# A change to a kernel

A Trainium2 kernel in raw Bass. Each change is traced through the code before it is run; then its result is given, and at the end why.

## The inputs

From the reference program:

~~~python
kernel_name = 'mk_gnn_ffn_d2_gnn_r16_7dde6c'
~~~

The reference program's inputs, by name, type and shape:

~~~text
x: float32 [3125, 256]
src: int32 [103125]
dst: int32 [103125]
edge_attr_8: float32 [103125, 8]
L0_gnn_W: float32 [256, 256]
L0_gnn_a_left: float32 [8, 32]
L0_gnn_a_right: float32 [8, 32]
L0_ffn_gate_w: float32 [256, 16]
L0_ffn_gate_b: float32 [16]
L0_ffn_w1: float32 [16, 256, 512]
L0_ffn_w2: float32 [16, 256, 512]
L0_ffn_w3: float32 [16, 512, 256]
L1_gnn_W1: float32 [256, 256]
L1_gnn_as1: float32 [256]
L1_gnn_ad1: float32 [256]
L1_gnn_b1: float32 [256]
L1_gnn_W2: float32 [256, 256]
L1_gnn_as2: float32 [256]
L1_gnn_ad2: float32 [256]
L1_gnn_b2: float32 [256]
L1_gnn_W3: float32 [256, 256]
L1_gnn_as3: float32 [256]
L1_gnn_ad3: float32 [256]
L1_gnn_b3: float32 [256]
L1_ffn_attention_mask: float32 [8, 1, 1, 256]
L1_ffn_wr: float32 [256, 1]
L1_ffn_br: float32 [1]
L1_ffn_w1: float32 [256, 1024]
L1_ffn_b1: float32 [1024]
L1_ffn_w2: float32 [1024, 256]
L1_ffn_b2: float32 [256]
~~~

## The kernel

This version passes the check below. Parts that the changes do not touch are left out, as marked.

~~~python
import numpy as np
import concourse.bass as bass
from concourse import mybir
from contextlib import ExitStack
F32 = mybir.dt.float32
BF16 = mybir.dt.bfloat16
I32 = mybir.dt.int32
ALU = mybir.AluOpType
ACT = mybir.ActivationFunctionType
AX = mybir.AxisListType
P = 128
N = 3125
D = 256
E = 103125
HEADS, CH = 8, 32
NB = -(-N // P)
NP = NB * P
DL = 16
SA, SC = 8, 392
NS = SA * SC
assert NS >= N and DL * SA == P
WIN = NP // DL
# ... lines 23 to 25 left out
ET = -(-E // P)
EC = -(-ET // P)
GROUP = 6
ECOL = ET + GROUP
SLOPE = 0.2
PAD = 4000.0
BIG = 1024.0
NEG = -1.0e30
WQ, WPQ = 2, WIN // 2
HG = P // CH
PASSES = HEADS // HG
FULL = N // P
PART = 5
NPART = NB // PART
EXTRA = N - FULL * P
# ... lines 41 to 52 left out
class Chain:
    def __init__(self, eng, sem, base=0):
        self.eng, self.sem, self.base, self.n = eng, sem, base, 0
    def __call__(self, ins):
        ins.then_inc(self.sem, 1)
        self.n += 1
        return ins
    def wait(self):
        self.eng.wait_ge(self.sem, self.base + self.n)
@phase
def edges_nodes_phase(nc, g, src, dst, x_in, w, a_l, a_r, hx, spare):
    with ExitStack() as ctx:
        sb = lambda n, s, d=F32: ctx.enter_context(nc.sbuf_tensor(n, s, d))
        sem = lambda n: new_semaphore(nc, g, n)
# ... lines 67 to 79 left out
        rows = sb("rows", [1, 4, WIN])
        zero = sb("zero_row", [1, WIN])
        psT = [ctx.enter_context(nc.psum_tensor(f"psT{i}", [P, 512], F32)) for i in range(2)]
        s_pad, s_in, s_ci, s_f, s_T, s_Tc, s_mm, s_mmd, s_mmb, s_v, s_w, s_wd, s_wr = (
            sem(n) for n in ("s_pad", "s_in", "s_ci", "s_f", "s_T", "s_Tc", "s_mm", "s_mmd", "s_mmb", "s_v",
                             "s_w", "s_wd", "s_wr"))
# ... lines 86 to 88 left out
        R = D + 2 * HEADS
# ... lines 90 to 97 left out
        st = sb("p0_st", [P, NB, 6])
        mv = sb("p0_mv", [P, NB, 2])
        rs = sb("p0_rs", [P, 2, NB])
        xT = sb("p0_xT", [P, 2, 2, P])
        wn = sb("p0_wn", [P, 2, D])
        wT = sb("p0_wT", [P, 2, D])
        A = sb("p0_A", [P, 2, 2 * HEADS])
        wx = sb("p0_wx", [P, 2, R])
        le = sb("p0_le", [P, HEADS * NB])
        lr = sb("p0_lr", [LR, 2, NL, P])
        psX = [ctx.enter_context(nc.psum_tensor(f"p0_x{i}", [P, 512], F32)) for i in range(2)]
        psH = [ctx.enter_context(nc.psum_tensor(f"p0_h{i}", [P, 512], F32)) for i in range(2)]
        psW = [ctx.enter_context(nc.psum_tensor(f"p0_w{i}", [P, 512], F32)) for i in range(2)]
        (s_xpad, s_st, s_mv, s_sq, s_rs, s_n, s_xT, s_xc, s_h, s_hc, s_wn, s_wT, s_wTc, s_z, s_a, s_wa, s_wx, s_le, s_l, s_lc,
         s_el) = (sem(f"p0_{n}") for n in ("s_xpad", "s_st", "s_mv", "s_sq", "s_rs", "s_n", "s_xT", "s_xc", "s_h", "s_hc",
                                           "s_wn", "s_wT", "s_wTc", "s_z", "s_a", "s_wa", "s_wx", "s_le", "s_l", "s_lc", "s_el"))
# ... lines 114 to 182 left out
                    nc.tensor.transpose(psT[n % 2][:, 0:r], ef[0:r, k, q, :], g["ident"][0:r, 0:r]).then_inc(s_T, 1)
# ... lines 184 to 186 left out
                    last = nc.tensor.transpose(psW[k][:, m * P:(m + 1) * P], wn[:, m, k * P:(k + 1) * P], g["ident"][:, :])
# ... lines 188 to 200 left out
                    last = nc.tensor.transpose(psX[b % 2][:, k * P:(k + 1) * P], x[:, b, k * P:(k + 1) * P], g["ident"][:, :])
# ... lines 202 to 217 left out
                nc.tensor.transpose(psW[j % 2][0:LR, 0:P], le[:, j * LR:(j + 1) * LR], g["ident"][:, :]).then_inc(s_l, 1)
# ... lines 219 to 276 left out
            def normalise(p):
                part = slice(p * PART, (p + 1) * PART)
                dve.wait_ge(s_x[p], 16 if p < NPART - 1 else 32)
                for b in range(p * PART, (p + 1) * PART):
                    cs(nc.vector.bn_stats(st[:, b, :], x[:, b, :]))
                cs.wait()
                for b in range(p * PART, (p + 1) * PART):
                    cs(nc.vector.bn_aggr(mv[:, b, :], st[:, b, :]))
                cs.wait()
                nc.vector.tensor_scalar(rs[:, 0, part], mv[:, part, 1], 1e-5, None, ALU.add).then_inc(s_mv, 1)
                dve.wait_ge(s_sq, p + 1)
                nc.vector.reciprocal(rs[:, 1, part], rs[:, 1, part]).then_inc(s_rs, 1)
                dve.wait_ge(s_rs, p + 1)
                for b in range(p * PART, (p + 1) * PART):
                    nc.vector.tensor_scalar(x[:, b, :], x[:, b, :], mv[:, b, 0:1], rs[:, 1, b:b + 1],
                                            ALU.subtract, ALU.mult).then_inc(s_n, 1)
# ... lines 293 to 368 left out
def adjacency_phase(nc, g, el, mask):
    with ExitStack() as ctx:
        sb = lambda n, s, d=F32: ctx.enter_context(nc.sbuf_tensor(n, s, d))
        sem = lambda n: new_semaphore(nc, g, n)
# ... lines 373 to 391 left out
        ps = [ctx.enter_context(nc.psum_tensor(f"cnt{i}", [P, 512], F32)) for i in range(4)]
        pm = [ctx.enter_context(nc.psum_tensor(f"maskrow{i}", [P, 512], F32)) for i in range(OUT)]
        s_k, s_c, s_st, s_oh, s_used, s_xst, s_xoh, s_xused, s_log, s_sum, s_maskD, s_maskA = (
            sem(n) for n in ("s_k", "s_c", "s_stage", "s_onehots", "s_used", "s_xstage", "s_xonehots", "s_xused",
                             "s_log", "s_summed", "s_mask_by_vector", "s_mask_by_scalar"))
# ... lines 397 to 424 left out
            nc.vector.tensor_scalar(minus[:, :], g["ident"][:, :], -1.0, None, ALU.mult).then_inc(s_k, 1)
            nc.vector.tensor_copy(identb[:, :], g["ident"][:, :]).then_inc(s_k, 1)
# ... lines 427 to 527 left out
        def _(act):
# ... lines 529 to 545 left out
            for w in range(WIN):
# ... lines 547 to 549 left out
                nc.scalar.activation(miss[:, w % ROWS, :], ps[w % 4][:, 0:SC], ACT.Relu, bias=b_neg[:, :],
                                     scale=NEG).then_inc(s_log, 1)
# ... lines 552 to 564 left out
        def _(sp):
            for j in range(ROWS):
                sp.sem_inc(s_out[j], 16)
            for w in range(WIN):
                s_copied, already = copied(w)
                sp.wait_ge(s_copied, already + (1 if by_vector(w) else OUT - 1))
# ... lines 571 to 579 stand in the diff
DROP_Q = 15
DROP_R = (N - L1_LOOPS) // DROP_Q
assert DROP_R * DROP_Q == N - L1_LOOPS and DROP_R <= P
@phase
def node_phase(nc, g, name, xt, x_in=None, y=None, y_in=None, x_out=None, xn_out=None, xn_store=None,
               gelu=False, layernorm=True, x_tile=None, gate=None, s_kept=None):
    with ExitStack() as ctx:
        sb = lambda n, s, d=F32: ctx.enter_context(nc.sbuf_tensor(f"{name}_{n}", s, d))
        sem = lambda n: new_semaphore(nc, g, f"{name}_{n}")
        ps = [ctx.enter_context(nc.psum_tensor(f"{name}_ps{i}", [P, 512], F32)) for i in range(4)]
        s_gelu, s_pad, s_sum, s_c, s_mv, s_sq, s_n, s_T, s_xt, s_out = (
            sem(n) for n in ("s_gelu", "s_pad", "s_sum", "s_c", "s_mv", "s_sq", "s_n", "s_T", "s_xt", "s_out"))
        s_in = [sem(f"s_in{i}") for i in range(NPART)]
        s_yin = [sem(f"s_yin{i}") for i in range(NPART)]
        if layernorm:
            x = x_tile if x_tile is not None else sb("x", [P, NB, D])
            xn = xn_out if xn_out is not None else sb("xn", [P, NB, D])
            st = sb("st", [P, NB, 6])
            mv = sb("mv", [P, NB, 2])
            rs = sb("rs", [P, 4, NB])
        else:
            xn = y
        if gate is not None:
            gate_dram, gw, logits = gate
# ... lines 604 to 635 left out
        def _(dve):
            c = Chain(dve, s_c)
            def add(p):
                part = slice(p * PART, (p + 1) * PART)
                dve.wait_ge(s_in[p], 16 if p < NPART - 1 else 32)
                if y is not None:
                    if y_in is not None:
                        dve.wait_ge(s_yin[p], 16)
                    if gelu:
                        dve.wait_ge(s_gelu, p + 1)
                    nc.vector.tensor_tensor(x[:, part, :], x[:, part, :], y[:, part, :], ALU.add).then_inc(s_sum, 1)
# ... lines 647 to 661 left out
            def normalise(p):
                part = slice(p * PART, (p + 1) * PART)
                dve.wait_ge(s_sq, p + 1)
                step(nc.vector.reciprocal(rs[:, 1, part], rs[:, 1, part]))
                for b in range(p * PART, (p + 1) * PART):
                    nc.vector.tensor_scalar(xn[:, b, :], x[:, b, :], mv[:, b, 0:1], rs[:, 1, b:b + 1],
                                            ALU.subtract, ALU.mult).then_inc(s_n, 1)
            if layernorm:
                nc.vector.memset(x[:, FULL, :], 0.0).then_inc(s_pad, 1)
                add(0)
# ... lines 672 to 682 stand in the diff
                    nc.vector.tensor_copy(xt[:, :, b * P:(b + 1) * P],
                                          ps[b % 4][:, 0:2 * P].rearrange("p (k n) -> p k n", k=2)).then_inc(s_xt, 1)
# ... lines 685 to 733 left out
def heads_phase(nc, g, hx, el, mask, y_dram):
    with ExitStack() as ctx:
        sb = lambda n, s, d=F32: ctx.enter_context(nc.sbuf_tensor(f"hd_{n}", s, d))
        sem = lambda n: new_semaphore(nc, g, f"hd_{n}")
# ... lines 738 to 743 left out
        spare = sb("spare", [1, 1])
# ... lines 745 to 752 left out
        s_lk, s_nm, s_ex, s_T, s_ev, s_mm, s_sum, s_rd, s_y, s_oT, s_yT, s_fold, s_lin, s_lexp, s_lone, s_lln, s_lneg, s_lout, s_lkept = (
            sem(n) for n in names)
# ... lines 755 to 832 left out
            nc.vector.tensor_reduce(fold[:, :], g["ident"][:, :].rearrange("p (j c) -> p c j", c=CH), AX.X,
                                    ALU.add).then_inc(s_fold, 1)
# ... lines 835 to 881 left out
        def _(pe):
# ... lines 883 to 892 left out
                    last = nc.tensor.transpose(psT[gi % 2][0:r, t * P:(t + 1) * P], sc[:, u % 3, c0:c0 + r], g["ident"][:, :])
# ... lines 894 to 920 left out
# ... lines 921 to 959 stand in the diff
                sp.dma_start(x[:, b:b + full, :],
                             x_in[b * P:(b + full) * P, :].rearrange("(b p) f -> p b f", p=P)).then_inc(s_in[p], 16)
                if full < PART:
                    sp.wait_ge(s_pad, 1)
                    sp.dma_start(x[0:EXTRA, FULL, :], x_in[FULL * P:N, :]).then_inc(s_in[p], 16)
# ... lines 965 to 967 left out
        def _(dve):
# ... lines 969 to 998 left out
            def normalise(b):
                nc.vector.tensor_scalar(x[:, b, :], x[:, b, :], mv[:, b, 0:1], rs[:, 1, b:b + 1],
                                        ALU.subtract, ALU.mult).then_inc(s_n, 1)
# ... lines 1002 to 1028 left out
            copy_h(NB - 1)
# ... lines 1030 to 1045 stand in the diff
            def second_root(group, n):
                act.wait_ge(s_mv, n)
                nc.scalar.activation(rs[:, 3, group], rs[:, 2, group], ACT.Sqrt, scale=float(D)).then_inc(s_sq, 1)
            def copy_x(b):
                act.wait_ge(s_xT, b + 1)
# ... lines 1051 to 1054 left out
            def copy_el(b):
                act.wait_ge(s_e, b + 1)
                w = min(P, NS - b * P)
                e = psE[b % 2][:, 0:w]
# ... lines 1059 to 1069 stand in the diff
                if b == first.stop - 1:
# ... lines 1071 to 1074 left out
            for b in range(NB - 3, NB):
# ... lines 1076 to 1097 stand in the diff
                    pe.wait_ge(s_xc, b - 1)
                for k in range(2):
                    last = nc.tensor.transpose(psX[b % 2][:, k * P:(k + 1) * P], x[:, b, k * P:(k + 1) * P], g["ident"][:, :])
                last.then_inc(s_xT, 1)
# ... lines 1102 to 1112 left out
                nc.tensor.matmul(psE[b % 2][:, 0:P], hx[:, b, D + 1:R1].broadcast_to([P, P]), g["ident"][:, :],
                                 start=True, stop=True).then_inc(s_e, 1)
            for b in range(NB + 2):
# ... lines 1116 to 1118 left out
                    project(b - 1)
# ... lines 1120 to 1126 stand in the diff
        sc = sb("scores", [P, 3, NS])
        pT = sb("probsT", [P, 2, 7 * P])
        yb = sb("y", [P, 2, D])
# ... lines 1130 to 1136 left out
        spare = sb("spare", [1, 1])
        psT = [ctx.enter_context(nc.psum_tensor(f"ly_psT{i}", [P, 1024], F32)) for i in range(2)]
        psO = [ctx.enter_context(nc.psum_tensor(f"ly_psO{i}", [P, 512], F32)) for i in range(2)]
        psX = ctx.enter_context(nc.psum_tensor("ly_psX", [P, 512], F32))
        psH = ctx.enter_context(nc.psum_tensor("ly_psH", [P, 512], F32))
        names = ("s_bias", "s_leaky", "s_nm", "s_has", "s_exp", "s_turned", "s_copied", "s_products", "s_sum", "s_rden",
                 "s_y", "s_gelu", "s_xT", "s_xc", "s_h", "s_hc", "s_e", "s_ec", "s_leaky_part", "s_nm_part")
# ... lines 1144 to 1149 stand in the diff
        EARLY = NB - 2
        @block.sync
        def _(sp):
            for l in range(LAYERS):
                sp.dma_start(bb[:, l, :], a[f"L1_gnn_b{l + 1}"].rearrange("(o n) -> o n", o=1).broadcast_to([P, D])).then_inc(s_bias, 16)
            for B in range(2, BLOCKS):
# ... lines 1156 to 1161 stand in the diff
                l, b, c = B // NB, B % NB, B % 3
# ... lines 1163 to 1170 left out
                nc.vector.tensor_tensor_reduce(out=sc[:, c, :], in0=sc[:, c, :], in1=mask[:, B % 2, :],
                                               scale=1.0, scalar=3.0e38, op0=ALU.add, op1=ALU.min,
# ... lines 1173 to 1227 left out
            def copy_el(B):
                l, b = B // NB, B % NB
                w = min(P, NS - b * P)
                dve.wait_ge(s_e, B + 1)
# ... lines 1232 to 1246 stand in the diff
                        first_maxima(l + 1, 0)
                    if following and b >= 1:
# ... lines 1249 to 1253 left out
                if following:
                    copy_el(B0 + NB - 2)
                    copy_x(B0 + NB - 1)
# ... lines 1257 to 1262 stand in the diff
                c = B % 3
# ... lines 1264 to 1269 left out
            def copy_out(B, gi):
# ... lines 1271 to 1274 left out
                w = TG[gi] * P
# ... lines 1276 to 1282 stand in the diff
                exps(B0, 0)
                exps(B0, 1)
                for b in range(NB):
                    for gi in range(4):
# ... lines 1287 to 1296 stand in the diff
                B, gi = n // 4, n % 4
# ... lines 1298 to 1304 left out
                    last = nc.tensor.transpose(psT[gi % 2][0:r, t * P:(t + 1) * P], sc[:, B % 3, c0:c0 + r], g["ident"][:, :])
# ... lines 1306 to 1323 left out
                    last = nc.tensor.transpose(psX[:, k * P:(k + 1) * P], yb[:, B % 2, k * P:(k + 1) * P], g["ident"][:, :])
# ... lines 1325 to 1333 left out
            def spread_el(B):
                l, b = B // NB, B % NB
                pe.wait_ge(s_hc, B + 1)
                if B:
# ... lines 1338 to 1343 stand in the diff
                transposes(B0 * 4)
                for b in range(NB):
                    for gi in range(4):
# ... lines 1347 to 1350 left out
                        if following and gi == 0 and b >= 2:
                            spread_el(B0 + b - 2)
                        if following and gi == 2 and b >= 1:
# ... lines 1354 to 1364 stand in the diff
HALF = CT * P // 2
assert NCH * CT == NB and HALF <= 512
HB = HID // P
NT = (2 * N + XE * (P - 1)) // P
# ... lines 1369 to 1375 stand in the diff
        gb = sb("gate_b", [P, XE])
        lg = sb("logits", [P, NB, XE])
# ... lines 1378 to 1388 left out
        before = sb("before", [P, P])
# ... lines 1390 to 1408 left out
        psv = ctx.enter_context(nc.psum_tensor("rt_ps_inverse", [P, 512], F32))
        back = sb("slot_source", [P, 3, NT])
# ... lines 1411 to 1416 stand in the diff
            sem(n) for n in ("s_in", "s_io", "s_c", "s_z", "s_e", "s_one", "s_hot", "s_rank", "s_zero", "s_clear",
                             "s_selectors", "s_inverse"))
        block = ctx.enter_context(nc.Block())
        rows = lambda b: P if b < FULL else EXTRA
        IOTAS = 9
        @block.sync
        def _(sp):
            sp.dma_start(gb[:, :], a["L0_ffn_gate_b"].rearrange("(o n) -> o n", o=1).broadcast_to([P, XE])).then_inc(s_in, 16)
            sp.wait_ge(s_zero, 1)
            for rows_ in spare:
                sp.dma_start(rows_[NP:NP + P, :], zero[:, :]).then_inc(s_clear, 16)
            sp.dma_start(dv[:, :], g["diag_dram"][L1_LOOPS:N].rearrange("(r q) -> r q", q=DROP_Q)).then_inc(s_din, 16)
# ... lines 1429 to 1434 stand in the diff
            sp.wait_ge(s_clear, 16 * len(spare))
# ... lines 1436 to 1454 left out
        def _(pe):
            pe.wait_ge(s_hot, 1)
            pe.wait_ge(s_io, IOTAS)
            for o, w in ((psw, before), (pst, ones)):
                nc.tensor.matmul(o[:, 0:FULL * XE], w[:, :], hot[:, 2, 0:FULL, :].rearrange("p b e -> p (b e)"),
                                 start=True, stop=True)
# ... lines 1461 to 1466 stand in the diff
                    r = rows(b)
# ... lines 1468 to 1471 left out
        @block.scalar
# ... lines 1473 to 1478 stand in the diff
            wide = lambda v: v.rearrange("p (b o) -> p b o", o=1).broadcast_to([P, NB, XE])
            blocks = lambda p: p[:, 0:NB * XE].rearrange("p (b e) -> p b e", b=NB)
# ... lines 1481 to 1551 left out
            step(nc.vector.tensor_scalar(back[:, 0, :], back[:, 0, :], -1.0, 1.0, ALU.mult, ALU.add))
# ... lines 1553 to 1559 stand in the diff
        x = tile("x", [P, NB, D])
        xn = tile("xn", [P, NB, D])
        logits = ctx.enter_context(nc.psum_tensor("rn_ps_logits", [P, 512], F32))
        with ExitStack() as first:
            xt = first.enter_context(nc.sbuf_tensor("xt1", [P, 2, NP], F32))
            y = first.enter_context(nc.sbuf_tensor("y1", [P, NB, D], F32))
# ... lines 1566 to 1572 stand in the diff
        sb = lambda n, s, d=F32: ctx.enter_context(nc.sbuf_tensor(f"moe_{n}", s, d))
        sem = lambda n: new_semaphore(nc, g, f"moe_{n}")
        WS = XE // 2
# ... lines 1576 to 1584 left out
        s_w = [sem(f"s_w12_{i}") for i in range(WS)]
        s_x = [sem(f"s_x{i}") for i in range(2)]
        s_st = sem("s_added")
        s_xt, s_xc, s_h1, s_h2, s_sil, s_hid, s_o, s_y = (
# ... lines 1589 to 1591 left out
        ident = g["ident"]
# ... lines 1593 to 1692 left out
MB = MH // P
# ... lines 1694 to 1700 stand in the diff
        w1 = sb("w1", [P, 2, MH])
# ... lines 1702 to 1709 stand in the diff
        low = sb("low", [P, P])
# ... lines 1711 to 1713 left out
        hid = sb("hidden", [P, 2, MB, CT * P])
# ... lines 1715 to 1741 stand in the diff
                sp.dma_start(out[b * P:(b + n) * P, :].rearrange("(b p) f -> p b f", p=P), res[:, b:b + n, :]).then_inc(s_st, 16)
            sp.dma_start(out[FULL * P:N, :], res[0:EXTRA, FULL, :]).then_inc(s_st, 16)
            sp.wait_ge(s_st, 16 * (NPART + 1))
        @block.gpsimd
# ... lines 1746 to 1761 stand in the diff
                for k in range(2):
                    last = nc.tensor.matmul(psw[c % 2][:, 0:WCOLS], wr[:, k:k + 1].broadcast_to([P, P]),
                                            xt[:, k, c * WCOLS:(c + 1) * WCOLS], start=k == 0, stop=k == 1)
                last.then_inc(s_w, 1)
# ... lines 1766 to 1790 left out
                    outputs(c - 1)
# ... lines 1792 to 1798 stand in the diff
                                     bias=br[:, :]).then_inc(s_row, 1)
            act.wait_ge(s_in, 64)
# ... lines 1801 to 1817 left out
            outputs(NCH - 1)
# ... lines 1819 to 1825 stand in the diff
                dve.wait_ge(s_row, ((b + 1) * P - 1) // WCOLS + 1)
                nc.vector.scalar_tensor_tensor(spread[:, b, :], row[:, b * P:(b + 1) * P], 1.0, g["ident"][:, :],
# ... lines 1828 to 1834 stand in the diff
                if b:
                    c(nc.vector.tensor_scalar(junk[:, 0:b * P], row[:, 0:b * P], mine, None, ALU.is_ge, ALU.add,
# ... lines 1837 to 1846 left out
                c.wait()
            for i in range(1, 4):
                c(nc.vector.tensor_tensor(cnt[:, 0, :], cnt[:, 0, :], cnt[:, i, :], ALU.add))
# ... lines 1850 to 1856 stand in the diff
                    dve.wait_ge(s_y2, o - 1)
                nc.vector.tensor_tensor(tmp[:, o % 2, :], ff[:, o, :], b2[:, :], ALU.add).then_inc(s_y1, 1)
                dve.wait_ge(s_y1, o + 1)
                nc.vector.scalar_tensor_tensor(res[:, o, :], tmp[:, o % 2, :], ws[:, o:o + 1], res[:, o, :],
                                               ALU.mult, ALU.add).then_inc(s_y2, 1)
def program(nc, a, out):
    g = {"semaphores": []}
    with ExitStack() as ctx:
        sb = lambda n, s, d=F32: ctx.enter_context(nc.sbuf_tensor(n, s, d))
        dram = lambda n, s: nc.dram_tensor(n, s, F32).ap()
# ... lines 1867 to 1869 left out
        g["el_dram"] = dram("el_dram", [HEADS, NP])
        g["el_slope_dram"] = dram("el_slope_dram", [HEADS, NP])
# ... lines 1872 to 1878 stand in the diff
            sbh = lambda n, sh: s.enter_context(nc.sbuf_tensor(n, sh, F32))
            hx = sbh("hx0", [P, NB, D + 2 * HEADS])
            el = sbh("el_heads", [P, HG, 2, NS])
            mask = sbh("mask_heads", [P, 2, NS])
            with ExitStack() as early:
# ... lines 1884 to 1890 left out
                adjacency_phase(nc, g, el, mask)
            heads_phase(nc, g, hx, el, mask, y_dram)
# ... lines 1893 to 1915 stand in the diff
# ... lines 1916 to 1929 left out
~~~

## The check

Each version is built for the chip and then run in the instruction-level simulator with its race detector on. The run must end, and the outputs must be finite and agree with the reference within bounds. A version can fail by a data race, a semaphore race, a deadlock, NaN or inf, wrong values, a read of memory that it has not written, or a refusal by the build. The simulator fills memory that was never written with NaN and refuses most reads of bytes that still belong to an earlier tile.

## Change 1, to the kernel above

~~~diff
--- before.py
+++ after.py
@@ -571,9 +571,6 @@
                 sp.dma_start(view[w], logc[:, w % ROWS, :]).then_inc(s_out[w % ROWS], 16)
             for j in range(ROWS):
                 sp.wait_ge(s_out[j], 16 * (WIN // ROWS) + 16)
-def load_nodes(eng, tile, rows, sem):
-    eng.dma_start(tile[:, 0:FULL, :], rows[0:FULL * P, :].rearrange("(b p) f -> p b f", p=P)).then_inc(sem, 16)
-    eng.dma_start(tile[0:N - FULL * P, FULL, :], rows[FULL * P:N, :]).then_inc(sem, 16)
 def store_nodes(eng, tile, rows, sem):
     eng.dma_start(rows[0:FULL * P, :].rearrange("(b p) f -> p b f", p=P), tile[:, 0:FULL, :]).then_inc(sem, 16)
     eng.dma_start(rows[FULL * P:N, :], tile[0:N - FULL * P, FULL, :]).then_inc(sem, 16)
@@ -672,11 +669,12 @@
                 for p in range(NPART):
                     stats(p)
                     deviation(p)
-                    if p:
-                        normalise(p - 1)
+                    if y_in is not None:
+                        normalise(p)
                     if p + 1 < NPART:
                         add(p + 1)
-                normalise(NPART - 1)
+                    if y_in is None:
+                        normalise(p)
             if not layernorm:
                 for b in range(NB):
                     dve.wait_ge(s_T, b + 1)
@@ -921,39 +919,28 @@
             transpose_sums(BLOCKS - 1)
 R1 = D + 2
 LAYERS = 3
+LAST_GROUPS = (5, 10, 15, 20, 23, NB)
 @phase
-def node_project_phase(nc, g, x_in, wx, hx, el, mask, a):
+def node_project_phase(nc, g, x_in, x, wx, hx, el, mask):
     with ExitStack() as ctx:
         sb = lambda n, s, d=F32: ctx.enter_context(nc.sbuf_tensor(f"np_{n}", s, d))
         sem = lambda n: new_semaphore(nc, g, f"np_{n}")
-        x = sb("x", [P, NB, D])
         st = sb("st", [P, NB, 6])
         mv = sb("mv", [P, NB, 2])
         rs = sb("rs", [P, 4, NB])
         xT = sb("xT", [P, 2, 2, P])
-        av = sb("a", [P, LAYERS, 2, 2])
-        wT = sb("wT", [P, 2, D])
         psX = [ctx.enter_context(nc.psum_tensor(f"np_x{i}", [P, 512], F32)) for i in range(2)]
         psH = [ctx.enter_context(nc.psum_tensor(f"np_h{i}", [P, 512], F32)) for i in range(2)]
-        psW = [ctx.enter_context(nc.psum_tensor(f"np_w{i}", [P, 512], F32)) for i in range(2)]
         psE = [ctx.enter_context(nc.psum_tensor(f"np_e{i}", [P, 512], F32)) for i in range(2)]
-        names = ("s_pad", "s_c", "s_mv", "s_sqrt", "s_n", "s_xT", "s_xc", "s_h", "s_hc", "s_e", "s_ec",
-                 "s_wT", "s_wTc", "s_wa", "s_wx")
-        (s_pad, s_c, s_mv, s_sq, s_n, s_xT, s_xc, s_h, s_hc, s_e, s_ec, s_wT, s_wTc, s_wa, s_wx) = (
+        names = ("s_pad", "s_c", "s_mv", "s_sqrt", "s_n", "s_xT", "s_xc", "s_h", "s_hc", "s_e", "s_ec")
+        (s_pad, s_c, s_mv, s_sq, s_n, s_xT, s_xc, s_h, s_hc, s_e, s_ec) = (
             sem(n) for n in names)
-        s_w = [sem(f"s_w{l}") for l in range(LAYERS)]
-        s_a = [sem(f"s_a{l}") for l in range(LAYERS)]
         s_in = [sem(f"s_in{i}") for i in range(NPART)]
         s_first_masks = sem("s_first_masks")
         block = ctx.enter_context(nc.Block())
         GROUPS = (slice(0, 2 * PART), slice(2 * PART, NB))
         @block.sync
         def _(sp):
-            for l in range(LAYERS):
-                sp.dma_start(wx[l][:, :, 0:D], a[f"L1_gnn_W{l + 1}"].rearrange("(k p) n -> p k n", p=P)).then_inc(s_w[l], 16)
-                for i, n in enumerate(("as", "ad")):
-                    sp.dma_start(av[:, l, :, i:i + 1], a[f"L1_gnn_{n}{l + 1}"].rearrange("(k p o) -> p k o", p=P, o=1),
-                                 allow_slow_non_contiguous=True).then_inc(s_a[l], 16)
             for p in range(NPART):
                 b = p * PART
                 full = min(PART, FULL - b)
@@ -1030,16 +1017,6 @@
             dve.wait_ge(s_first_masks, 32)
         @block.scalar
         def _(act):
-            def weights(l):
-                for k in range(2):
-                    act.wait_ge(s_wT, 2 * l + k + 1)
-                    if l:
-                        act.wait_ge(s_wa, 2 * l)
-                    nc.scalar.activation(wT[:, k, :], psW[k][:, 0:D], ACT.Copy).then_inc(s_wTc, 1)
-                for k in range(2):
-                    act.wait_ge(s_wa, 2 * l + k + 1)
-                    nc.scalar.activation(wx[l][:, k, D:D + 1], psW[k][:, D + 1:D + 2], ACT.Copy, scale=1.0 - SLOPE).then_inc(s_wx, 1)
-                    nc.scalar.activation(wx[l][:, k, D + 1:R1], psW[k][:, D:D + 1], ACT.Copy, scale=-1.0).then_inc(s_wx, 1)
             def root(group, n):
                 act.wait_ge(s_mv, n)
                 nc.scalar.activation(rs[:, 1, group], rs[:, 0, group], ACT.Sqrt).then_inc(s_sq, 1)
@@ -1059,11 +1036,8 @@
                 nc.scalar.activation(el[:, 0, b * P:b * P + w], e, ACT.Copy)
                 nc.scalar.activation(el[:, 1, b * P:b * P + w], e, ACT.Copy, scale=SLOPE).then_inc(s_ec, 1)
             first, second = GROUPS
-            weights(0)
-            weights(1)
             root(first, 1)
             second_root(first, 2)
-            weights(2)
             for b in range(NB):
                 if b == first.stop - 2:
                     root(second, 3)
@@ -1076,22 +1050,6 @@
                 copy_el(b)
         @block.tensor
         def _(pe):
-            for l in range(LAYERS):
-                pe.wait_ge(s_w[l], 16)
-                if l:
-                    pe.wait_ge(s_wx, 4 * l)
-                for k in range(2):
-                    for m in range(2):
-                        last = nc.tensor.transpose(psW[k][:, m * P:(m + 1) * P], wx[l][:, m, k * P:(k + 1) * P], g["ident"][:, :])
-                    last.then_inc(s_wT, 1)
-                pe.wait_ge(s_wTc, 2 * l + 2)
-                pe.wait_ge(s_a[l], 32)
-                for k in range(2):
-                    for m in range(2):
-                        last = nc.tensor.matmul(psW[k][:, D:D + 2], wT[:, m, k * P:(k + 1) * P], av[:, l, m, :],
-                                                start=m == 0, stop=m == 1)
-                    last.then_inc(s_wa, 1)
-            pe.wait_ge(s_wx, 4)
             def transpose_x(b):
                 pe.wait_ge(s_n, b + 1)
                 if b >= 2:
@@ -1120,7 +1078,7 @@
                 if b >= 2:
                     spread_el(b - 2)
 @phase
-def layers_phase(nc, g, wx, hx, el, mask, y_last, a):
+def layers_phase(nc, g, wx, hx, el, mask, y_last, x1, x, xt, wr, br, a):
     with ExitStack() as ctx:
         sb = lambda n, s, d=F32: ctx.enter_context(nc.sbuf_tensor(f"ly_{n}", s, d))
         sem = lambda n: new_semaphore(nc, g, f"ly_{n}")
@@ -1144,6 +1102,19 @@
         (s_bias, s_lk, s_nm, s_has, s_ex, s_T, s_ev, s_mm, s_sum, s_rd, s_y, s_g, s_xT, s_xc, s_h, s_hc, s_e, s_ec, s_lkp, s_nmp) = (
             sem(n) for n in names)
         s_mask = [sem(f"s_mask{i}") for i in range(2)]
+        st = sb("st", [P, NB, 6])
+        mv = sb("mv", [P, NB, 2])
+        rs = sb("rs", [P, 2, NB])
+        s_xpad, s_x1, s_c, s_add, s_mv, s_sq, s_n, s_nT, s_xt, s_wr = (
+            sem(n) for n in ("s_x1_padded", "s_x1", "s_c", "s_added", "s_variance", "s_deviation", "s_normalised",
+                             "s_normalised_T", "s_xt", "s_router_w"))
+        ends = [min(e, NB) for e in LAST_GROUPS]
+        group_of = lambda e: range(ends[ends.index(e) - 1] if e != ends[0] else 0, e)
+        def turned_in(b):
+            queue = [m for e in ends for m in group_of(e) if e + 2 <= b]
+            before = [m for e in ends for m in group_of(e) if e + 2 <= b - 1]
+            done = min(4 * max(0, b - 1 - (ends[0] + 1)), len(before)) if b > ends[0] + 2 else 0
+            return queue[done:done + 4]
         block = ctx.enter_context(nc.Block())
         halves = (slice(0, CUT), slice(CUT, NS))
         BLOCKS = LAYERS * NB
@@ -1156,6 +1127,14 @@
                 sp.wait_ge(s_nm, B - 1)
                 b = B % NB
                 sp.dma_start(mask[:, B % 2, :], g["mask_dram"][b * P:(b + 1) * P, :]).then_inc(s_mask[B % 2], 16)
+                if B == (LAYERS - 1) * NB + 1:
+                    sp.dma_start(wr[:, :], a["L1_ffn_wr"].rearrange("(k p) o -> p (k o)", p=P),
+                                 allow_slow_non_contiguous=True).then_inc(s_wr, 16)
+                    sp.dma_start(br[:, :], a["L1_ffn_br"].rearrange("(o n) -> o n", o=1).broadcast_to([P, 1])).then_inc(s_wr, 16)
+                    sp.wait_ge(s_xpad, 1)
+                    sp.dma_start(x[:, 0:FULL, :], x1[0:FULL * P, :].rearrange("(b p) f -> p b f", p=P)).then_inc(s_x1, 16)
+                    sp.dma_start(x[0:EXTRA, FULL, :], x1[FULL * P:N, :]).then_inc(s_x1, 16)
+            sp.wait_ge(s_wr, 32)
         @block.vector
         def _(dve):
             def maxima(B):
@@ -1232,15 +1211,60 @@
                 e = psX[:, 2 * P:2 * P + w]
                 nc.vector.tensor_copy(el[1 - l % 2][:, 0, b * P:b * P + w], e)
                 nc.vector.tensor_scalar(el[1 - l % 2][:, 1, b * P:b * P + w], e, SLOPE, None, ALU.mult).then_inc(s_ec, 1)
+            c = Chain(dve, s_c)
+            def add(b):
+                if b == 0:
+                    dve.wait_ge(s_x1, 32)
+                dve.wait_ge(s_g, (LAYERS - 1) * NB + b + 1)
+                nc.vector.tensor_tensor(x[:, b, :], x[:, b, :], y_last[:, b, :], ALU.add).then_inc(s_add, 1)
+                dve.wait_ge(s_add, b + 1)
+                c(nc.vector.bn_stats(st[:, b, :], x[:, b, :]))
+                c.wait()
+                c(nc.vector.bn_aggr(mv[:, b, :], st[:, b, :]))
+            def variance(group):
+                blocks = slice(group.start, group.stop)
+                c.wait()
+                nc.vector.tensor_scalar(rs[:, 0, blocks], mv[:, blocks, 1], 1e-5, None, ALU.add).then_inc(s_mv, 1)
+            def normalise(group, n):
+                blocks = slice(group.start, group.stop)
+                dve.wait_ge(s_sq, n)
+                c(nc.vector.reciprocal(rs[:, 1, blocks], rs[:, 1, blocks]))
+                c.wait()
+                for b in group:
+                    nc.vector.tensor_scalar(y_last[:, b, :], x[:, b, :], mv[:, b, 0:1], rs[:, 1, b:b + 1],
+                                            ALU.subtract, ALU.mult).then_inc(s_n, 1)
+            def sum_rows(group):
+                dve.wait_ge(s_n, group.stop)
+                for b in group:
+                    c(nc.vector.tensor_tensor(x[:, b, :], x[:, b, :], y_last[:, b, :], ALU.add))
+            def copy_turned(b):
+                dve.wait_ge(s_nT, b + 1)
+                nc.vector.tensor_copy(xt[:, :, b * P:(b + 1) * P],
+                                      (psX, psH)[b % 2][:, b // 2 % 2 * 2 * P:(b // 2 % 2 + 1) * 2 * P].rearrange("p (k n) -> p k n", k=2)).then_inc(s_xt, 1)
+            def finish(b):
+                if b >= 1:
+                    add(b - 1)
+                if b in ends:
+                    variance(group_of(b))
+                if b - 1 in ends:
+                    e = b - 1
+                    normalise(group_of(e), ends.index(e) + 1)
+                    sum_rows(group_of(e))
+                for m in turned_in(b):
+                    copy_turned(m)
             for l in range(LAYERS):
                 following = l < LAYERS - 1
                 B0 = l * NB
                 if l == 0:
                     maxima(B0)
                 maxima(B0 + 1)
+                if not following:
+                    nc.vector.memset(x[:, FULL, :], 0.0).then_inc(s_xpad, 1)
                 for b in range(NB):
                     if b + 2 < NB:
                         maxima(B0 + b + 2)
+                    if not following:
+                        finish(b)
                     if following and b >= 2:
                         copy_el(B0 + b - 2)
                     if following and b == NB - 1:
@@ -1257,6 +1281,18 @@
                     copy_h(B0 + NB - 1)
                     copy_el(B0 + NB - 1)
                     first_maxima(l + 1, 1)
+            add(NB - 1)
+            variance(group_of(NB))
+            if NB - 1 in ends:
+                normalise(group_of(NB - 1), len(ends) - 1)
+            normalise(group_of(NB), len(ends))
+            late = [m for b in range(NB, 2 * NB) for m in turned_in(b)]
+            for m in late:
+                copy_turned(m)
+            if NB - 1 in ends:
+                sum_rows(group_of(NB - 1))
+            sum_rows(group_of(NB))
+            c.wait()
         @block.scalar
         def _(act):
             def exps(B, j):
@@ -1276,7 +1312,13 @@
                 nc.scalar.activation(pT[:, gi % 2, 0:w], psT[gi % 2][:, 0:w], ACT.Copy).then_inc(s_ev, 1)
             def gelu(B):
                 act.wait_ge(s_y, B + 1)
-                nc.scalar.activation(yb[:, B % 2, :], yb[:, B % 2, :], ACT.Gelu).then_inc(s_g, 1)
+                row = yb[:, B % 2, :] if B // NB < LAYERS - 1 else y_last[:, B % NB, :]
+                nc.scalar.activation(row, row, ACT.Gelu).then_inc(s_g, 1)
+            def root(e):
+                group = group_of(e)
+                blocks = slice(group.start, group.stop)
+                act.wait_ge(s_mv, ends.index(e) + 1)
+                nc.scalar.activation(rs[:, 1, blocks], rs[:, 0, blocks], ACT.Sqrt).then_inc(s_sq, 1)
             for l in range(LAYERS):
                 following = l < LAYERS - 1
                 B0 = l * NB
@@ -1287,10 +1329,12 @@
                         copy_out(B0 + b, gi)
                         if gi % 2 == 1 and b + 1 < NB:
                             exps(B0 + b + 1, gi // 2)
-                        if gi == 1 and following and b >= 1:
+                        if gi == 1 and b >= 1:
                             gelu(B0 + b - 1)
-                if following:
-                    gelu(B0 + NB - 1)
+                        if gi == 3 and not following and b in ends:
+                            root(b)
+                gelu(B0 + NB - 1)
+            root(NB)
         @block.tensor
         def _(pe):
             def transposes(n):
@@ -1338,6 +1382,16 @@
                     pe.wait_ge(s_ec, B)
                 nc.tensor.matmul(psX[:, 2 * P:3 * P], hx[1 - l % 2][:, b, D + 1:R1].broadcast_to([P, P]), g["ident"][:, :],
                                  start=True, stop=True).then_inc(s_e, 1)
+            def turn_back(m):
+                if m < 4:
+                    pe.wait_ge(s_ec, (LAYERS - 1) * NB)
+                else:
+                    pe.wait_ge(s_xt, m - 3)
+                pe.wait_ge(s_n, m + 1)
+                for k in range(2):
+                    at = m // 2 % 2 * 2 * P + k * P
+                    last = nc.tensor.transpose((psX, psH)[m % 2][:, at:at + P], y_last[:, m, k * P:(k + 1) * P], g["ident"][:, :])
+                last.then_inc(s_nT, 1)
             for l in range(LAYERS):
                 following = l < LAYERS - 1
                 B0 = l * NB
@@ -1354,11 +1408,16 @@
                             transpose_x(B0 + b - 1)
                         if following and gi == 3 and b >= 1:
                             project(B0 + b - 1)
+                        if not following and gi < len(turned_in(b)):
+                            turn_back(turned_in(b)[gi])
                 if following:
                     spread_el(B0 + NB - 2)
                     transpose_x(B0 + NB - 1)
                     project(B0 + NB - 1)
                     spread_el(B0 + NB - 1)
+            for b in range(NB, 2 * NB):
+                for m in turned_in(b):
+                    turn_back(m)
 XE, HID = 16, 512
 CT = 5
 NCH = NB // CT
@@ -1369,7 +1428,7 @@
 assert NT % 2 == 0
 NPAIR = NT // 2
 @phase
-def router_phase(nc, g, ps, xn_rows, s_kept, n_kept, tok, wgt, tile_e, spare, w3, a):
+def router_phase(nc, g, ps, xn_rows, s_kept, n_kept, tok, wgt, tile_e, spare, w3, wx, a):
     with ExitStack() as ctx:
         sb = lambda n, s, d=F32: ctx.enter_context(nc.sbuf_tensor(f"rt_{n}", s, d))
         sem = lambda n: new_semaphore(nc, g, f"rt_{n}")
@@ -1411,6 +1470,12 @@
         dv = ctx.enter_context(nc.sbuf_tensor("rt_loops", [DROP_R, DROP_Q], F32))
         s_din, s_dout = sem("s_diagonal_in"), sem("s_diagonal_out")
         s_w3 = sem("s_w3")
+        av = sb("a", [P, LAYERS, 2, 2])
+        wT = sb("wT", [P, 2, D])
+        psW = [ctx.enter_context(nc.psum_tensor(f"rt_w{i}", [P, 512], F32)) for i in range(2)]
+        s_wT, s_wTc, s_wa, s_wx = (sem(n) for n in ("s_wT", "s_wTc", "s_wa", "s_wx"))
+        s_w = [sem(f"s_w{l}") for l in range(LAYERS)]
+        s_a = [sem(f"s_a{l}") for l in range(LAYERS)]
         psw = ctx.enter_context(nc.psum_tensor("rt_ps_within", [P, 512], F32))
         pst = ctx.enter_context(nc.psum_tensor("rt_ps_total", [P, 512], F32))
         s_in, s_io, s_c, s_z, s_e, s_one, s_hot, s_rank, s_zero, s_clear, s_sel, s_inv = (
@@ -1429,6 +1494,11 @@
             sp.wait_ge(s_din, 16)
             sp.dma_start(diagonal(g, L1_LOOPS, DROP_R, DROP_Q), dv[:, :].rearrange("p (q o) -> p q o", o=1),
                          allow_slow_non_contiguous=True).then_inc(s_dout, 16)
+            for l in range(LAYERS):
+                sp.dma_start(wx[l][:, :, 0:D], a[f"L1_gnn_W{l + 1}"].rearrange("(k p) n -> p k n", p=P)).then_inc(s_w[l], 16)
+                for i, n in enumerate(("as", "ad")):
+                    sp.dma_start(av[:, l, :, i:i + 1], a[f"L1_gnn_{n}{l + 1}"].rearrange("(k p o) -> p k o", p=P, o=1),
+                                 allow_slow_non_contiguous=True).then_inc(s_a[l], 16)
             for e in range(XE):
                 sp.dma_start(w3[:, e], a["L0_ffn_w3"][e, :, :].rearrange("(k p) n -> p k n", p=P)).then_inc(s_w3, 16)
             sp.wait_ge(s_kept, n_kept)
@@ -1461,6 +1531,21 @@
                 last = nc.tensor.matmul(o[:, FULL * XE:NB * XE], w[0:EXTRA, :], hot[0:EXTRA, 2, FULL, :],
                                         start=True, stop=True)
             last.then_inc(s_rank, 1)
+            for l in range(LAYERS):
+                pe.wait_ge(s_w[l], 16)
+                if l:
+                    pe.wait_ge(s_wx, 4 * l)
+                for k in range(2):
+                    for m in range(2):
+                        last = nc.tensor.transpose(psW[k][:, m * P:(m + 1) * P], wx[l][:, m, k * P:(k + 1) * P], g["ident"][:, :])
+                    last.then_inc(s_wT, 1)
+                pe.wait_ge(s_wTc, 2 * l + 2)
+                pe.wait_ge(s_a[l], 32)
+                for k in range(2):
+                    for m in range(2):
+                        last = nc.tensor.matmul(psW[k][:, D:D + 2], wT[:, m, k * P:(k + 1) * P], av[:, l, m, :],
+                                                start=m == 0, stop=m == 1)
+                    last.then_inc(s_wa, 1)
             for i in range(2):
                 pe.wait_ge(s_sel, i + 1)
                 for b in range(NB):
@@ -1473,6 +1558,18 @@
         def _(act):
             act.wait_ge(s_z, 1)
             nc.scalar.activation(lg[:, :, :], lg[:, :, :], ACT.Exp).then_inc(s_e, 1)
+            def weights(l):
+                for k in range(2):
+                    act.wait_ge(s_wT, 2 * l + k + 1)
+                    if l:
+                        act.wait_ge(s_wa, 2 * l)
+                    nc.scalar.activation(wT[:, k, :], psW[k][:, 0:D], ACT.Copy).then_inc(s_wTc, 1)
+                for k in range(2):
+                    act.wait_ge(s_wa, 2 * l + k + 1)
+                    nc.scalar.activation(wx[l][:, k, D:D + 1], psW[k][:, D + 1:D + 2], ACT.Copy, scale=1.0 - SLOPE).then_inc(s_wx, 1)
+                    nc.scalar.activation(wx[l][:, k, D + 1:R1], psW[k][:, D:D + 1], ACT.Copy, scale=-1.0).then_inc(s_wx, 1)
+            for l in range(LAYERS):
+                weights(l)
         @block.vector
         def _(dve):
             c = Chain(dve, s_c)
@@ -1553,7 +1650,7 @@
             step(nc.vector.scalar_tensor_tensor(tok[:, :], back[:, 0, :], dummy[:, :], back[:, 1, :], ALU.mult, ALU.add))
             step(nc.vector.tensor_copy(wgt[:, :], back[:, 2, :]))
 @phase
-def routed_nodes_phase(nc, g, x_in, y_dram, x1, xn1, tok, wgt, tile_e, w3, a):
+def routed_nodes_phase(nc, g, x_in, y_dram, x1, xn1, tok, wgt, tile_e, w3, wx, a):
     with ExitStack() as ctx:
         tile = lambda n, s: ctx.enter_context(nc.sbuf_tensor(f"rn_{n}", s, F32))
         s_stored = new_semaphore(nc, g, "rn_s_stored")
@@ -1566,7 +1663,7 @@
             gw = first.enter_context(nc.sbuf_tensor("gate_w", [P, 2, XE], F32))
             node_phase(nc, g, "n1", xt, x_in=x_in, y=y, y_in=y_dram, x_out=x1, xn_out=xn, xn_store=xn1, x_tile=x,
                        gate=(a["L0_ffn_gate_w"], gw, logits), s_kept=s_stored)
-        router_phase(nc, g, logits, xn, s_stored, 32 + 16 * NPART, tok, wgt, tile_e, (x1, xn1), w3, a)
+        router_phase(nc, g, logits, xn, s_stored, 32 + 16 * NPART, tok, wgt, tile_e, (x1, xn1), w3, wx, a)
 @phase
 def moe_phase(nc, g, tile_e, tok, wgt, xn_rows, x_rows, w3, a):
     with ExitStack() as ctx:
@@ -1694,7 +1791,7 @@
 KK = N // 2 - 1
 assert int(0.5 * N) - 1 == KK
 @phase
-def mod_phase(nc, g, xt, xn, ff, a, x3, out):
+def mod_phase(nc, g, xt, ff, res, wr, br, a, out):
     with ExitStack() as ctx:
         sb = lambda n, s, d=F32: ctx.enter_context(nc.sbuf_tensor(f"mod_{n}", s, d))
         sem = lambda n: new_semaphore(nc, g, f"mod_{n}")
@@ -1702,8 +1799,6 @@
         w2 = sb("w2", [P, MB, D])
         b1 = sb("b1", [P, MB])
         b2 = sb("b2", [P, D])
-        wr = sb("wr", [P, 2])
-        br = sb("br", [P, 1])
         wt = sb("weights", [P, NB])
         row = sb("weights_row", [P, NP])
         junk = sb("junk", [P, NP], BF16)
@@ -1715,27 +1810,22 @@
         spread = sb("spread", [P, NB, P])
         WCHUNKS = 8
         WCOLS = NP // WCHUNKS
-        res = sb("res", [P, NB, D])
         tmp = sb("tmp", [P, 2, D])
         ps1 = [ctx.enter_context(nc.psum_tensor(f"mod_h{i}", [P, 512], F32)) for i in range(4)]
         pso = [ctx.enter_context(nc.psum_tensor(f"mod_o{i}", [P, 512], F32)) for i in range(2)]
         psw = [ctx.enter_context(nc.psum_tensor(f"mod_psw{i}", [P, 512], F32)) for i in range(2)]
-        names = ("s_wr", "s_in", "s_k", "s_w", "s_wt", "s_row", "s_res", "s_sum", "s_h", "s_hid", "s_o", "s_ff", "s_c",
+        names = ("s_in", "s_k", "s_w", "s_wt", "s_row", "s_h", "s_hid", "s_o", "s_ff", "s_c",
                  "s_y1", "s_y2", "s_st")
-        (s_wr, s_in, s_k, s_w, s_wt, s_row, s_res, s_sum, s_h, s_hid, s_o, s_ff, s_c, s_y1, s_y2, s_st) = (
+        (s_in, s_k, s_w, s_wt, s_row, s_h, s_hid, s_o, s_ff, s_c, s_y1, s_y2, s_st) = (
             sem(n) for n in names)
         block = ctx.enter_context(nc.Block())
         line = lambda v, n: v.rearrange("(o n) -> o n", o=1).broadcast_to([P, n])
         @block.sync
         def _(sp):
-            sp.dma_start(wr[:, :], a["L1_ffn_wr"].rearrange("(k p) o -> p (k o)", p=P), allow_slow_non_contiguous=True).then_inc(s_wr, 16)
-            sp.dma_start(br[:, :], line(a["L1_ffn_br"], 1)).then_inc(s_wr, 16)
             sp.dma_start(w1[:, :, :], a["L1_ffn_w1"].rearrange("(k p) n -> p k n", p=P)).then_inc(s_in, 16)
             sp.dma_start(b1[:, :], a["L1_ffn_b1"].rearrange("(m p) -> p m", p=P), allow_slow_non_contiguous=True).then_inc(s_in, 16)
             sp.dma_start(w2[:, :, :], a["L1_ffn_w2"].rearrange("(k p) n -> p k n", p=P)).then_inc(s_in, 16)
             sp.dma_start(b2[:, :], line(a["L1_ffn_b2"], D)).then_inc(s_in, 16)
-            sp.wait_ge(s_k, 3)
-            load_nodes(sp, res, x3, s_res)
             for p in range(NPART):
                 b, n = p * PART, min(PART, FULL - p * PART)
                 sp.wait_ge(s_y2, (p + 1) * PART)
@@ -1746,16 +1836,13 @@
         def _(pool):
             nc.gpsimd.memset(low[:, :], 1.0).then_inc(s_k, 1)
             nc.gpsimd.memset(up[:, :], 1.0).then_inc(s_k, 1)
-            pool.wait_ge(s_k, 3)
+            pool.wait_ge(s_k, 2)
             nc.gpsimd.affine_select(out=low[:, :], in_=low[:, :], compare_op=ALU.is_gt, fill=0.0, base=0,
                                     pattern=[[-1, P]], channel_multiplier=1).then_inc(s_k, 1)
             nc.gpsimd.affine_select(out=up[:, :], in_=up[:, :], compare_op=ALU.is_ge, fill=0.0, base=0,
                                     pattern=[[1, P]], channel_multiplier=-1).then_inc(s_k, 1)
-            pool.wait_ge(s_res, 32)
-            nc.gpsimd.tensor_tensor(res[:, :, :], res[:, :, :], xn[:, :, :], ALU.add).then_inc(s_sum, 1)
         @block.tensor
         def _(pe):
-            pe.wait_ge(s_wr, 32)
             for c in range(WCHUNKS):
                 if c >= 2:
                     pe.wait_ge(s_row, c - 1)
@@ -1792,7 +1879,6 @@
             outputs(NCH - 1)
         @block.scalar
         def _(act):
-            act.wait_ge(s_wr, 32)
             for c in range(WCHUNKS):
                 act.wait_ge(s_w, c + 1)
                 nc.scalar.activation(row[:, c * WCOLS:(c + 1) * WCOLS], psw[c % 2][:, 0:WCOLS], ACT.Identity,
@@ -1819,7 +1905,6 @@
         @block.vector
         def _(dve):
             c = Chain(dve, s_c)
-            nc.vector.memset(res[:, FULL, :], 0.0).then_inc(s_k, 1)
             c(nc.vector.memset(cnt[:, :, :], 0.0))
             c.wait()
             for b in range(NB):
@@ -1828,7 +1913,7 @@
                                                ALU.mult, ALU.mult, accum_out=wt[:, b:b + 1]).then_inc(s_wt, 1)
             dve.wait_ge(s_wt, NB)
             dve.wait_ge(s_row, WCHUNKS)
-            dve.wait_ge(s_k, 5)
+            dve.wait_ge(s_k, 4)
             dve.wait_ge(s_in, 64)
             for b in range(NB):
                 mine = wt[:, b:b + 1]
@@ -1850,7 +1935,6 @@
                 c.wait()
             c(nc.vector.scalar_tensor_tensor(ws[:, :], cnt[:, 0, :], float(KK), wt[:, :], ALU.is_lt, ALU.mult))
             c.wait()
-            dve.wait_ge(s_sum, 1)
             for o in range(NB):
                 dve.wait_ge(s_ff, o + 1)
                 if o >= 2:
@@ -1872,7 +1956,6 @@
         g["diag_dram"] = dram("diag_dram", [N])
         x1 = dram("x1", [NP + P, D])
         xn1 = dram("xn1_dram", [NP + P, D])
-        x3 = dram("x3", [N, D])
         g["ident"] = sb("ident", [P, P])
         y_dram = dram("y_dram", [NP, D])
         with ExitStack() as s:
@@ -1893,23 +1976,24 @@
         tok = sb("slot_token", [P, NT], I32)
         wgt = sb("slot_gate", [P, NT])
         tile_e = sb("tile_expert", [1, NT], I32)
+        wx = [sb(f"wx_{l}", [P, 2, R1]) for l in range(LAYERS)]
         with nc.sbuf_tensor("moe_w3", [P, XE, HB, D], F32) as w3:
-            routed_nodes_phase(nc, g, a["x"], y_dram, x1, xn1, tok, wgt, tile_e, w3, a)
+            routed_nodes_phase(nc, g, a["x"], y_dram, x1, xn1, tok, wgt, tile_e, w3, wx, a)
             moe_phase(nc, g, tile_e, tok, wgt, xn1, x1, w3, a)
         hxb = sb("hx_b", [P, NB, R1])
         y = hxb[:, :, 0:D]
+        x = sb("x3", [P, NB, D])
+        xt = sb("xt", [P, 2, NP])
+        wr = sb("wr", [P, 2])
+        br = sb("br", [P, 1])
         with ExitStack() as s:
             sbl = lambda n, sh: s.enter_context(nc.sbuf_tensor(n, sh, F32))
             hxa = sbl("hx_a", [P, NB, R1])
-            el = [sbl(f"el_{i}", [P, 2, NS]) for i in range(2)]
-            wx = [sbl(f"wx_{l}", [P, 2, R1]) for l in range(LAYERS)]
+            el = [sbl("el_0", [P, 2, NS]), x[:, :, :].rearrange("p b d -> p (b d)")[:, 0:2 * NS].rearrange("p (i n) -> p i n", i=2)]
             mask = sbl("ly_mask", [P, 2, NS])
-            node_project_phase(nc, g, x1, wx, hxa, el[0], mask, a)
-            layers_phase(nc, g, wx, (hxa, hxb), el, mask, y, a)
-        xt = sb("xt", [P, 2, NP])
-        xn = sb("xn3", [P, NB, D])
-        node_phase(nc, g, "n3", xt, x_in=x1, y=y, gelu=True, x_out=x3, xn_out=xn)
-        mod_phase(nc, g, xt, xn, y, a, x3, out)
+            node_project_phase(nc, g, x1, x, wx, hxa, el[0], mask)
+            layers_phase(nc, g, wx, (hxa, hxb), el, mask, y, x1, x, xt, wr, br, a)
+        mod_phase(nc, g, xt, y, x, wr, br, a, out)
 _INS = ["x", "src", "dst", "L0_gnn_W", "L0_gnn_a_left", "L0_gnn_a_right", "L0_ffn_gate_w", "L0_ffn_gate_b", "L0_ffn_w1",
         "L0_ffn_w2", "L0_ffn_w3", "L1_gnn_W1", "L1_gnn_as1", "L1_gnn_ad1", "L1_gnn_b1", "L1_gnn_W2", "L1_gnn_as2",
         "L1_gnn_ad2", "L1_gnn_b2", "L1_gnn_W3", "L1_gnn_as3", "L1_gnn_ad3", "L1_gnn_b3", "L1_ffn_wr", "L1_ffn_br",
~~~

### Trace

1. Hunks in diff order.
- `load_nodes` is removed.
- `node_phase`: `normalise(p)` moves before or after `add(p + 1)`, by `y_in`.
- `node_project_phase`: `x` becomes a parameter. The weight folding leaves, with `av`, `wT`, `psW`, `s_w`, `s_a`, `s_wT`, `s_wTc`, `s_wa`, `s_wx`.
- `layers_phase` setup: takes `x1, x, xt, wr, br`; adds `st`, `mv`, `rs`, ten semaphores, `ends`, `group_of`, `turned_in`.
- Its sync loads: `wr`, `br` and `x` at B = 51.
- Its vector engine: `add`, `variance`, `normalise`, `sum_rows`, `copy_turned`, `finish` and a tail.
- Its scalar engine: gelu for the last layer, in `y_last`, and `root`.
- Its PE: `turn_back` into `psX` and `psH`, and a tail.
- `router_phase`: the weight folding arrives, with `av`, `wT`, two `psW` banks.
- `routed_nodes_phase` passes `wx`.
- `mod_phase`: `res`, `wr`, `br` are parameters; `s_wr`, `s_res`, `s_sum` vanish; `s_k` drops from 5 to 4.
- `program`: no `x3` DRAM or `n3`; `x`, `xt`, `wr`, `br` allocated earlier; `el[1]` aliases `x`; `wx` allocated earlier.

2. Only `n1` still uses layernorm in the printed callers, with `y_in=y_dram`. Its loop is stats(p), deviation(p), normalise(p), add(p+1). `normalise` waits `s_sq` p+1, which follows `deviation(p)`. No later `add` is needed to compute the deviation of p. The scalar engine's lines are left out, so its half of this handshake is not visible.

3. Folding in the router, l = 0: PE waits `s_w[0]` 16, transposes, and `s_wT` reaches 2. ACT copies on 1 and 2, so `s_wTc` = 2 and PE goes on. The matmuls raise `s_wa` to 2, and ACT writes columns D and D+1, giving `s_wx` = 4. For l = 1 PE waits `s_wx` 4, and ACT waits `s_wa` 2 before reusing `wT`. For l = 2 the values are 8 and 4. The DMA that fills `wx[l][:, :, 0:D]` is complete at 16 by `s_w[l]`, as the Trainium skill's DMA page requires. PE and ACT touch the same `psW` bank only across these waits. The counts balance.

4. Does removing `pe.wait_ge(s_wx, 4)` in the projection expose `wx`? The writers now run in `router_phase`, whose block ends before `moe_phase`. `wx` is allocated outside both phases, so its bytes stay.

5. Does `el[1]` fit in `x`? x has 25·256 = 6400 floats and `2 * NS` = 6272. In layer 2 the reads use `el[0]`, and `el[1]` was last read for B = 49. The load of `x` comes in sync trip B = 51, after `sp.wait_ge(s_nm, B - 1)` = 50, which covers B = 49. Row FULL also waits for `s_xpad`. The memset follows `maxima(51)`, whose mask DMA is issued before `sp.wait_ge(s_xpad, 1)` in the same trip. No cycle there.

6. SBUF bytes per partition in the layers, visible tiles: hx_b 25800, x 25600, xt 25600, hx_a 25800, el_0 25088, mask 25088, wx 6192, scores 37632, probsT 7168, y 2048, bb 3072, st+mv+rs 1000, ident 512, slots 768. That sums to 211368, against about 212992 usable. Lines 1130 to 1136 hold more tiles, so the total cannot be formed. A refusal for space stays a possibility.

7. `mod_phase`: `s_k` gets 2 memsets and 2 selects, so `pool.wait_ge(s_k, 2)` and `dve.wait_ge(s_k, 4)` match. `res` is x1 + gelu(y) from `add`, plus the normalised rows from `sum_rows`: the same sum as before. `ff` aliases `y_last`, whose last readers precede the phase end.

8. Last-layer pipeline, b = 1: `add(0)` waits `s_g` 51. ACT reaches `gelu(50)` at b = 1, gi = 1. It needs `maxima(52)`, which DVE did at b = 0. At b = 5, `add(4)` and `variance(0..4)` make `s_mv` 1; ACT runs `root(5)` at gi = 3. At b = 6, `normalise` waits `s_sq` 1. These close. Whether `s_y` is raised in the last layer stands in omitted lines.

9. `turned_in(b)`, with ends = [5, 10, 15, 20, 23, 25] and `done = min(4 * max(0, b - 1 - 6), len(before))` for b > 7.
- b = 7: queue 0..4, done 0, gives [0, 1, 2, 3].
- b = 8: before has 5, done = min(4, 5) = 4, gives [4].
- b = 9: done = min(8, 5) = 5, gives [].
- b = 12: queue 0..9, before (e + 2 <= 11) has 5, done = min(20, 5) = 5, gives [5, 6, 7, 8].
- b = 13: before (e + 2 <= 12) has 10, done = min(24, 10) = 10, gives []. Is block 9 taken later?
- b = 14, 15, 16: queue and before both have 10, done 10, [].
- b = 17: queue 0..14, before 10, done 10, gives [10, 11, 12, 13].
- b = 18: before 15, done 15, [].
Block 9 is never returned; likewise 14, and 19 after b = 22 gives [15..18]. The cap takes everything available at the previous block as finished, though only four were taken.

10. Semaphores with that list. After b = 12, nine transposes and nine copies are done: `s_nT` = 9, `s_xt` = 9. At b = 17 on PE: `turn_back(10)` waits `s_xt` 7 and makes `s_nT` 10; 11 waits 8, makes 11; 12 waits 9, makes 12; 13 waits `s_xt` 10. DVE in `finish(17)`: `copy_turned(10)` waits `s_nT` 11, met; `s_xt` = 10, so PE does 13 and `s_nT` = 13. `copy_turned(11)` waits 12 and `copy_turned(12)` waits 13, both met. `copy_turned(13)` waits `s_nT` 14, while only 13 increments have been made.

11. Can PE supply the fourteenth? Its next `turn_back` stands at b = 22. To get there ACT must run `exps` for block offset 20, whose `maxima` DVE issues at b = 18. DVE is parked in b = 17. So ACT stops at the latest for that `maxima`, PE stops behind ACT, and DVE stops for `s_nT`: a closed cycle on every schedule.

12. Another place: `turn_back(2)` writes `psX` columns 256..511 once `s_ec` is 50 and `s_n` is 3, while `copy_turned(0)` may be reading columns 0..255. The PSUM page says that a PE write and a Vector read of one bank and quadrant collide even at disjoint columns. Nothing printed orders these two. That depends on timing and on whether the detector works by bank or by byte.

13. Weighing: the missing block 9 is certain and stops the vector engine at b = 17 of the last layer. The same-bank access at b = 7 is earlier but only possible, and the space total is unresolved. The forecast is that the run never ends, with DVE waiting for `s_nT` to reach 14.

Verdict before the run: it deadlocks (chance of passing: 4 in 100).

### Result

The version failed with a data race.

~~~text
PsumBankConflict: PSUM bank conflict (core 0): DVE READ(ly_psX) and the earlier PE WRITE(ly_psX) both use PSUM bank 6, partitions 0-31, and nothing orders them: the earlier instruction is PE instruction #16785 and engine DVE is only synchronized with PE instructions through #16757.
Prior Instruction I-50639 :  PE Matmult out=[dt.float32@ly_psX_set+384:[[512, 128], [1, 128]]] in=[dt.float32@ident_set:[[128, 128], [1, 128]], dt.float32@hx_b_set+644:[[6450, 128], [1, 128]]] start_tensor_calc=True stop_tensor_calc=True is_transpose=True tile_size=(128, 128) tile_position=(0, 0)  update:S[ly_s_normalised_T]++1
Current Instruction I-44622 : DVE TensorCopy wait:S[ly_s_normalised_T]>=1 out=[dt.float32@xt_set:[[6400, 128], [3200, 2], [1, 128]]] in=[dt.float32@ly_psX_set:[[512, 128], [1, 256]]]  update:S[ly_s_xt]++1
~~~

## Trying a fix

Step 12: the PE write at `ly_psX` +384, reading `hx_b` +644 (2·258 + 128), is `turn_back(2)`, k = 1; the DVE read is `copy_turned(0)`, block 0. Each transpose must await copy m - 2. Steps 9 to 11 hold too, so `turned_in` needs a true count.

~~~diff
--- before.py
+++ after.py
@@ -1112,8 +1112,10 @@
         group_of = lambda e: range(ends[ends.index(e) - 1] if e != ends[0] else 0, e)
         def turned_in(b):
-            queue = [m for e in ends for m in group_of(e) if e + 2 <= b]
-            before = [m for e in ends for m in group_of(e) if e + 2 <= b - 1]
-            done = min(4 * max(0, b - 1 - (ends[0] + 1)), len(before)) if b > ends[0] + 2 else 0
-            return queue[done:done + 4]
+            done, taken = 0, []
+            for i in range(b + 1):
+                queue = [m for e in ends for m in group_of(e) if e + 2 <= i]
+                taken = queue[done:done + 4]
+                done += len(taken)
+            return taken
         block = ctx.enter_context(nc.Block())
         halves = (slice(0, CUT), slice(CUT, NS))
@@ -1384,8 +1386,8 @@
                                  start=True, stop=True).then_inc(s_e, 1)
             def turn_back(m):
-                if m < 4:
+                if m < 2:
                     pe.wait_ge(s_ec, (LAYERS - 1) * NB)
                 else:
-                    pe.wait_ge(s_xt, m - 3)
+                    pe.wait_ge(s_xt, m - 1)
                 pe.wait_ge(s_n, m + 1)
                 for k in range(2):
~~~

`s_xt` at m - 1 puts `copy_turned(m - 2)` before the next write of its bank. The lists become 0..3 at b = 7, 4 at b = 8, 9 at b = 13, and reach 24 in the tail. The new risk is a cycle: at gi = 2 PE waits for `finish(b)`, whose `add(b - 1)` needs `gelu` at gi = 1. PE has likely issued the transposes for that already. The tail and `mod_phase` have not been exercised. Chance of passing: 80 in 100.

The patched version passed the check.

The run confirms that with both hunks no race is reported and the last layer and its tail end with right values; the patched version was not run on a chip. It cures the race. PE may now be at most two blocks ahead of the copies, where the change allowed four, so a bank never holds two uncopied blocks and the halves in `at` now buy nothing. No run tested the `turned_in` hunk alone. "Each transpose must await copy m - 2" holds from block 2 on. The forecast's "likely" rests on left-out PE lines.

## Why change 1 failed

The deciding rule is that order must hold per bank and quadrant, not per column; the Trainium skill's PSUM page states it. Before the change the last layer used neither `psX` nor `psH`, and `n3` copied each block from its own bank of four, `ps[b % 4]`. The `m - 3` branch had the same fault as the `m < 4` branch: block 4 waited for copy 0 while, as far as the printed lines show, copy 2 could read the other half.

A chip would be exposed too: by the same page, overlapping accesses raise `PSUM_COLLISION` and readers mostly get wrong data. Whether they overlap there was not run.

The trace in hindsight. Step 12 found the exact pair but called it dependent on timing and on a detector that might work by byte, and step 13 ranked it "only possible". That was assumed. With no wait for a copy in the `m < 4` branch, the order is missing on every schedule, and block 2 comes at b = 7, well before b = 17, so the race had to rank first.

The arithmetic of steps 9 to 11 recounts correctly. The failing run stopped earlier, so that hang was never run; the patched version removes it by counting what each earlier call took.

Step 12 could also have followed the `m - 3` branch. The space doubt of step 6 did not come true: this version was built and run. Its sum of visible tiles also left out `wr`, `br` and `spare`, 16 bytes per partition before padding.

To carry over. When a change packs two tiles into one PSUM bank to deepen a PE-to-Vector pipeline, check that a wait, or a chain of waits, orders each PE write against every Vector read of that bank and quadrant, not only of the reused columns. The same holds for any two of the engines PE, Vector and Scalar, two reads included. Treat missing order as a failure of this order-based checker, without arguing about timing.
